# First full version of a four-stage hybrid layer (decay attention, MoE, tanh scan, MoE) in raw Bass, with hand-counted semaphores and a chunked software pipeline

A Trainium2 kernel in raw Bass, reviewed for correctness before it was run.

## The reference

~~~python
import numpy as np
import jax
import jax.numpy as jnp
def _softmax(x, axis=-1):
    return jax.nn.softmax(x, axis=axis)
def _gelu(x):
    return jax.nn.gelu(x, approximate=True)
def _silu(x):
    return jax.nn.silu(x)
def _sigmoid(x):
    return jax.nn.sigmoid(x)
def _layernorm(x, axis=-1, eps=1e-05):
    m = jnp.mean(x, axis=axis, keepdims=True)
    v = jnp.var(x, axis=axis, keepdims=True)
    return (x - m) / jnp.sqrt(v + eps)
def _scatter_add(tgt, idx, src, axis=0):
    return tgt.at[idx].add(src)
def _segment_sum(src, seg, n):
    return jax.ops.segment_sum(src, seg, n)
kernel_name = 'mk_hybrid_d1_jaxref_r8_48d409'
def setup_inputs(seed: int=0):
    np.random.seed(seed)
    _w = jnp.asarray
    def _L0_attn_a_setup():
        import jax, jax.numpy as jnp
        import numpy as np
        GAMMA = 0.9
        SCALE_BASE = 512.0
        def _xpos(x, downscale=False):
            B, L, D = x.shape
            half = D // 2
            scale_vec = (jnp.arange(0, D, 2, dtype=jnp.float32) + 0.4 * D) / (1.4 * D)
            power = jnp.arange(L, dtype=jnp.float32) / SCALE_BASE
            scale = scale_vec[None, :] ** power[:, None]
            if downscale:
                scale = 1.0 / scale
            inv_freq = 1.0 / 10000.0 ** (jnp.arange(half, dtype=jnp.float32) / half)
            sinusoid = jnp.arange(L, dtype=jnp.float32)[:, None] * inv_freq[None, :]
            sin = jnp.repeat(jnp.sin(sinusoid) * scale, 2, axis=-1)
            cos = jnp.repeat(jnp.cos(sinusoid) * scale, 2, axis=-1)
            x_even = x[..., 0::2]
            x_odd = x[..., 1::2]
            rot = jnp.stack((-x_odd, x_even), axis=-1).reshape(x.shape)
            return x * cos + rot * sin
        def _get_D(seq_len):
            n = jnp.arange(seq_len, dtype=jnp.float32)[:, None]
            m = jnp.arange(seq_len, dtype=jnp.float32)[None, :]
            D = GAMMA ** jnp.abs(n - m)
            return D
        key = jax.random.key(seed)
        k1, k2, k3, k4 = jax.random.split(key, 4)
        B, L, H, Dh = (8, 256, 128, 128)
        X = jax.random.normal(k1, (B, L, H), dtype=jnp.float32)
        W_Q = jax.random.normal(k2, (H, Dh), dtype=jnp.float32) / H
        W_K = jax.random.normal(k3, (H, Dh), dtype=jnp.float32) / H
        W_V = jax.random.normal(k4, (H, Dh), dtype=jnp.float32) / H
        return {'X': X, 'W_Q': W_Q, 'W_K': W_K, 'W_V': W_V}
    _L0_attn_a_in = _L0_attn_a_setup()
    def _L0_attn_b_setup():
        import jax, jax.numpy as jnp
        import numpy as np
        DIM = 128
        STATE = 32
        B, S = (4, 512)
        key = jax.random.key(seed)
        ks = jax.random.split(key, 8)
        sc_b = 1.0 / np.sqrt(DIM)
        sc_c = 1.0 / np.sqrt(STATE)
        return {'x': jax.random.normal(ks[0], (B, S, DIM), dtype=jnp.float32), 'A': jax.random.normal(ks[1], (STATE,), dtype=jnp.float32) * 0.02, 'B_w': jax.random.uniform(ks[2], (STATE, DIM), minval=-sc_b, maxval=sc_b), 'B_b': jax.random.uniform(ks[3], (STATE,), minval=-sc_b, maxval=sc_b), 'C_w': jax.random.uniform(ks[4], (DIM, STATE), minval=-sc_c, maxval=sc_c), 'C_b': jax.random.uniform(ks[5], (DIM,), minval=-sc_c, maxval=sc_c), 'D_w': jax.random.uniform(ks[6], (DIM, DIM), minval=-sc_b, maxval=sc_b), 'D_b': jax.random.uniform(ks[7], (DIM,), minval=-sc_b, maxval=sc_b)}
    _L0_attn_b_in = _L0_attn_b_setup()
    def _L0_ffn_setup():
        import jax, jax.numpy as jnp
        import numpy as np
        B, S, D = (4, 64, 128)
        E, K, H = (64, 8, 32)
        ES, HS = (2, 256)
        key = jax.random.key(seed)
        ks = jax.random.split(key, 8)
        scale = 0.02
        rn = lambda k, shape, s: jax.random.normal(k, shape, jnp.float32) * s
        return {'x': rn(ks[0], (B, S, D), 1.0), 'router_w': rn(ks[1], (D, E), scale), 'router_b': jnp.zeros((E,), jnp.float32), 'w1': rn(ks[2], (E, D, H), scale), 'b1': jnp.zeros((E, H), jnp.float32), 'w2': rn(ks[3], (E, H, D), scale), 'b2': jnp.zeros((E, D), jnp.float32), 'sw1': rn(ks[4], (ES, D, HS), scale), 'sb1': jnp.zeros((ES, HS), jnp.float32), 'sw2': rn(ks[5], (ES, HS, D), scale), 'sb2': jnp.zeros((ES, D), jnp.float32)}
    _L0_ffn_in = _L0_ffn_setup()
    _d = {'L0_attn_a_X': _L0_attn_a_in['X'], 'L0_attn_a_W_Q': _L0_attn_a_in['W_Q'], 'L0_attn_a_W_K': _L0_attn_a_in['W_K'], 'L0_attn_a_W_V': _L0_attn_a_in['W_V'], 'L0_attn_b_A': _L0_attn_b_in['A'], 'L0_attn_b_B_w': _L0_attn_b_in['B_w'], 'L0_attn_b_B_b': _L0_attn_b_in['B_b'], 'L0_attn_b_C_w': _L0_attn_b_in['C_w'], 'L0_attn_b_C_b': _L0_attn_b_in['C_b'], 'L0_attn_b_D_w': _L0_attn_b_in['D_w'], 'L0_attn_b_D_b': _L0_attn_b_in['D_b'], 'L0_ffn_router_w': _L0_ffn_in['router_w'], 'L0_ffn_router_b': _L0_ffn_in['router_b'], 'L0_ffn_w1': _L0_ffn_in['w1'], 'L0_ffn_b1': _L0_ffn_in['b1'], 'L0_ffn_w2': _L0_ffn_in['w2'], 'L0_ffn_b2': _L0_ffn_in['b2'], 'L0_ffn_sw1': _L0_ffn_in['sw1'], 'L0_ffn_sb1': _L0_ffn_in['sb1'], 'L0_ffn_sw2': _L0_ffn_in['sw2'], 'L0_ffn_sb2': _L0_ffn_in['sb2']}
    _x0 = _d['L0_attn_a_X']
    _d['L0_attn_a_X'] = jax.random.normal(jax.random.fold_in(jax.random.key(seed), 1), (8, 512, 128), dtype=_x0.dtype)
    del _x0
    return _d
def reference(L0_attn_a_X, L0_attn_a_W_Q, L0_attn_a_W_K, L0_attn_a_W_V, L0_attn_b_A, L0_attn_b_B_w, L0_attn_b_B_b, L0_attn_b_C_w, L0_attn_b_C_b, L0_attn_b_D_w, L0_attn_b_D_b, L0_ffn_router_w, L0_ffn_router_b, L0_ffn_w1, L0_ffn_b1, L0_ffn_w2, L0_ffn_b2, L0_ffn_sw1, L0_ffn_sb1, L0_ffn_sw2, L0_ffn_sb2):
    def _L0_attn_a_ref(X, W_Q, W_K, W_V):
        import jax, jax.numpy as jnp
        import numpy as np
        GAMMA = 0.9
        SCALE_BASE = 512.0
        def _xpos(x, downscale=False):
            B, L, D = x.shape
            half = D // 2
            scale_vec = (jnp.arange(0, D, 2, dtype=jnp.float32) + 0.4 * D) / (1.4 * D)
            power = jnp.arange(L, dtype=jnp.float32) / SCALE_BASE
            scale = scale_vec[None, :] ** power[:, None]
            if downscale:
                scale = 1.0 / scale
            inv_freq = 1.0 / 10000.0 ** (jnp.arange(half, dtype=jnp.float32) / half)
            sinusoid = jnp.arange(L, dtype=jnp.float32)[:, None] * inv_freq[None, :]
            sin = jnp.repeat(jnp.sin(sinusoid) * scale, 2, axis=-1)
            cos = jnp.repeat(jnp.cos(sinusoid) * scale, 2, axis=-1)
            x_even = x[..., 0::2]
            x_odd = x[..., 1::2]
            rot = jnp.stack((-x_odd, x_even), axis=-1).reshape(x.shape)
            return x * cos + rot * sin
        def _get_D(seq_len):
            n = jnp.arange(seq_len, dtype=jnp.float32)[:, None]
            m = jnp.arange(seq_len, dtype=jnp.float32)[None, :]
            D = GAMMA ** jnp.abs(n - m)
            return D
        B, L, H = X.shape
        D = _get_D(L)
        Q = _xpos(X @ W_Q)
        K = _xpos(X @ W_K, downscale=True)
        V = X @ W_V
        scores = jnp.einsum('bqd,bkd->bqk', Q, K)
        p_attn = jax.nn.softmax(scores, axis=-1)
        p_attn = p_attn * D[None, :, :]
        return jnp.einsum('bqk,bkv->bqv', p_attn, V)
    def _L0_attn_b_ref(x, A, B_w, B_b, C_w, C_b, D_w, D_b):
        import jax, jax.numpy as jnp
        import numpy as np
        DIM = 128
        STATE = 32
        B, S = (4, 512)
        Bu = jnp.einsum('bsd,nd->bsn', x, B_w) + B_b
        Du = jnp.einsum('bsd,ed->bse', x, D_w) + D_b
        Aexp = jnp.exp(A)[None, :]
        state0 = jnp.zeros((x.shape[0], A.shape[0]), dtype=x.dtype)
        def step(state, bu_t):
            state = jnp.tanh(state * Aexp + bu_t)
            return (state, state)
        _, states = jax.lax.scan(step, state0, jnp.swapaxes(Bu, 0, 1))
        states = jnp.swapaxes(states, 0, 1)
        y = jnp.einsum('bsn,en->bse', states, C_w) + C_b + Du
        return y
    def _L0_ffn_ref(x, router_w, router_b, w1, b1, w2, b2, sw1, sb1, sw2, sb2):
        import jax, jax.numpy as jnp
        import numpy as np
        B, S, D = (4, 64, 128)
        E, K, H = (64, 8, 32)
        ES, HS = (2, 256)
        b_, s_, d_ = x.shape
        xf = x.reshape(-1, d_)
        probs = jax.nn.softmax(xf @ router_w + router_b, axis=-1)
        tw, ti = jax.lax.top_k(probs, K)
        tw = tw / jnp.sum(tw, axis=-1, keepdims=True)
        def body(acc, p):
            W1, B1, W2, B2, e = p
            h = jax.nn.silu(xf @ W1 + B1) @ W2 + B2
            cw = jnp.sum(jnp.where(ti == e, tw, 0.0), axis=-1)
            return (acc + cw[:, None] * h, None)
        routed, _ = jax.lax.scan(body, jnp.zeros_like(xf), (w1, b1, w2, b2, jnp.arange(w1.shape[0])))
        def shared_mlp(W1, B1, W2, B2):
            return jax.nn.silu(xf @ W1 + B1) @ W2 + B2
        shared = jnp.sum(jax.vmap(shared_mlp)(sw1, sb1, sw2, sb2), axis=0)
        return (routed + shared).reshape(b_, s_, d_)
    x = L0_attn_a_X
    x = x + _L0_attn_a_ref(_layernorm(x, axis=-1), L0_attn_a_W_Q, L0_attn_a_W_K, L0_attn_a_W_V)
    x = x + _L0_ffn_ref(_layernorm(x, axis=-1), L0_ffn_router_w, L0_ffn_router_b, L0_ffn_w1, L0_ffn_b1, L0_ffn_w2, L0_ffn_b2, L0_ffn_sw1, L0_ffn_sb1, L0_ffn_sw2, L0_ffn_sb2)
    x = x + _L0_attn_b_ref(_layernorm(x, axis=-1), L0_attn_b_A, L0_attn_b_B_w, L0_attn_b_B_b, L0_attn_b_C_w, L0_attn_b_C_b, L0_attn_b_D_w, L0_attn_b_D_b)
    x = x + _L0_ffn_ref(_layernorm(x, axis=-1), L0_ffn_router_w, L0_ffn_router_b, L0_ffn_w1, L0_ffn_b1, L0_ffn_w2, L0_ffn_b2, L0_ffn_sw1, L0_ffn_sb1, L0_ffn_sw2, L0_ffn_sb2)
    return x
_drawn_inputs = setup_inputs
def setup_inputs(seed=0):
    import zlib
    import numpy as np
    out = dict(_drawn_inputs(seed))
    spreads = {'L0_ffn_router_b': (0.0, 0.1),
     'L0_ffn_b1': (0.0, 0.8),
     'L0_ffn_b2': (0.0, 0.1),
     'L0_ffn_sb1': (0.0, 0.1),
     'L0_ffn_sb2': (0.0, 0.1)}
    factors = {'L0_attn_a_W_Q': 8.0,
     'L0_attn_a_W_K': 8.0,
     'L0_attn_a_W_V': 8.0,
     'L0_attn_b_A': 6.345,
     'L0_ffn_w1': 7.891,
     'L0_ffn_w2': 7.116}
    for name, (base, spread) in spreads.items():
        noise = np.random.default_rng([zlib.crc32(name.encode()), seed]).standard_normal(out[name].shape)
        drawn = base * np.exp(spread * noise) if base else spread * noise
        out[name] = jnp.asarray(drawn.astype(out[name].dtype))
    for name, factor in factors.items():
        out[name] = (out[name] * factor).astype(out[name].dtype)
    return out
~~~

## The kernel

A first version; none has passed the check yet.

The kernel runs xPos attention batch by batch, keeps all heads in SBUF, and then streams 64-token chunks through MoE, the tanh recurrence and a second MoE in one software pipeline. Iteration `c` runs the first MoE on chunk `c`, the scan on chunk `c-1` and the second MoE on chunk `c-2`. Layer norms, routing, residuals and scan projections go into fixed slots between the expert matmuls. Affine counters (`fills`, `norms`, `job`) and direct expressions in `c` give the pipeline's semaphore targets, so one body serves both the unrolled ends and the `Fori` middle. The expert up-projection uses float32r high and low parts to stay close to fp32.

~~~python
from contextlib import ExitStack
import numpy as np
import concourse.bass as bass
from concourse import mybir
F32 = mybir.dt.float32
F32R = mybir.dt.float32r
ALU = mybir.AluOpType
ACT = mybir.ActivationFunctionType
AX_X = mybir.AxisListType.X
P = 128
NB, L, D = 8, 512, 128
NE, HE = 64, 32
TC = 64
NC = L // TC
G = NB // 2
NS = 4
NR = NE * HE // P
NH = NS + NR
STATE = 32
LAG = 2
NSB = 4
EPS = 1e-5
GAMMA = 0.9
SCALE_BASE = 512.0
STEPS_PER_SLOT = 2
LOWEST = -3.0e38
SIDE = {
    "finish2": (3, NC + 2, 1, 0),
    "prepare2": (2, NC + 1, 2, 1),
    "finish1": (0, NC - 1, 1, 0),
    "prepare1": (-1, NC - 2, 3, 1),
    "scan_out": (1, NC, 0, 1),
    "scan_in": (0, NC - 1, 1, 2),
}
STEADY = (3, NC - 1)
def has(task, c):
    return not isinstance(c, int) or SIDE[task][0] <= c <= SIDE[task][1]
def before(task, c):
    lo, hi = SIDE[task][:2]
    return max(0, min(c - lo, hi - lo + 1)) if isinstance(c, int) else c - lo
def fills(bank, task, c):
    total = 0
    for name, row in SIDE.items():
        if row[2 + bank]:
            total = total + before(name, c) * row[2 + bank]
    for name, row in SIDE.items():
        if name == task:
            break
        if has(name, c):
            total = total + row[2 + bank]
    return total
def norms(task, c):
    order = ("prepare2", "prepare1", "scan_in")
    total = NB
    for name in order:
        total = total + before(name, c)
    for name in order[:order.index(task)]:
        if has(name, c):
            total = total + 1
    return total
def job(second, c):
    if not isinstance(c, int):
        return 2 * c - 2 + second
    first_before = max(0, min(c, NC))
    second_before = max(0, min(c - 2, NC))
    return first_before + second_before + (1 if second and 0 <= c < NC else 0)
def program(nc, X, Wqk, Wv, ropes, Dtab, ident, W1, W2, B1, B2, SB2, RW, RB, Sel, Acol, BwT, Bb, Ck,
            CD, DwT, out):
    ctx = ExitStack()
    with ctx:
        def sb(name, shape, dt=F32):
            return ctx.enter_context(nc.sbuf_tensor(name, shape, dt))
        def sem(name):
            return ctx.enter_context(nc.semaphore(name))
        ps = [ctx.enter_context(nc.psum_tensor(f"bank{i}", [P, 512], F32)) for i in range(8)]
        scores_ps, pT_ps, heads_ps = ps[0:2], ps[2:4], ps[4]
        proj_ps, side_ps = [ps[5], ps[7]], ps[6]
        hid_ps, gate_ps, y_ps, side = ps[0:2], ps[2:4], ps[4:6], ps[6:8]
        wqk = sb("wqk", [P, 4, D])
        wv = sb("wv", [P, D])
        rope = sb("rope", [P, 4, L])
        dtab = sb("dtab", [P, 4, L])
        idn = sb("idn", [P, P])
        w1raw = sb("w1raw", [P, NH * P])
        w1h = sb("w1h", [P, NH * P], F32R)
        w1l = sb("w1l", [P, NH * P], F32R)
        w2 = sb("w2", [P, NH, D])
        b1 = sb("b1", [P, NH])
        b2raw = sb("b2raw", [P, D])
        b2h = sb("b2h", [P, D], F32R)
        b2l = sb("b2l", [P, D], F32R)
        sb2 = sb("sb2", [P, 2])
        sb2sum = sb("sb2sum", [P, 1])
        rw = sb("rw", [P, NE])
        rb = sb("rb", [P, NE])
        selraw = sb("selraw", [P, NR * P])
        sel = sb("sel", [P, NR * P], F32R)
        acol = sb("acol", [P, 1])
        aexp = sb("aexp", [P, 1])
        bwT = sb("bwT", [P, STATE])
        bb = sb("bb", [P, 1])
        ck = sb("ck", [P, G, D])
        cd = sb("cd", [2, D])
        ones2 = sb("ones2", [2, P])
        dwT = sb("dwT", [P, D])
        mhalf = sb("mhalf", [P, 4])
        stats = sb("stats", [P, 4, 6])
        mv = sb("mv", [P, 4, 2])
        veps = sb("veps", [P, 4])
        rstd = sb("rstd", [P, 4])
        xn = sb("xn", [P, 4, D])
        xT = sb("xT", [P, 512])
        xin = sb("xin", [P, 4, D])
        rot = sb("rot", [P, 4, L])
        qT = sb("qT", [P, L])
        kT = sb("kT", [P, L])
        v = sb("v", [P, 4, D])
        nmax = sb("nmax", [P, 4])
        rsum = sb("rsum", [P, 4])
        rinv = sb("rinv", [P, 4])
        p = sb("p", [P, 2, L])
        pd = sb("pd", [P, 4, L])
        heads = sb("heads", [P, NB, L])
        xres = sb("xres", [P, G, D])
        headc = sb("headc", [P, NB, TC])
        x1 = sb("x1", [P, G, D])
        x2 = sb("x2", [P, G, D])
        x2d = sb("x2d", [P, G, D])
        x3 = sb("x3", [P, G, D])
        x3keep = sb("x3keep", [P, G, D])
        fin = sb("fin", [P, G, D])
        xh = [sb(f"xh{i}", [P, 512], F32R) for i in range(2)]
        xl = [sb(f"xl{i}", [P, 512], F32R) for i in range(2)]
        gateT = [sb(f"gateT{i}", [P, 512], F32R) for i in range(2)]
        lg = sb("lg", [P, 2, G, NE])
        top = sb("top", [P, G, 8])
        ex = sb("ex", [P, 2, G, NE])
        gsum = sb("gsum", [P, G])
        ginv = sb("ginv", [P, G])
        gate = sb("gate", [P, G, NE])
        gate2 = sb("gate2", [P, G, 2, NE])
        hid = sb("hid", [P, NSB, 512])
        yT = sb("yT", [P, 512])
        bu = sb("bu", [P, 2, TC])
        st = sb("st", [P, 2, TC])
        u = sb("u", [P, 2])
        w_attn = sem("w_attn")
        w_ffn = sem("w_ffn")
        consts_ready = sem("consts_ready")
        split_hi = sem("split_hi")
        split_done = sem("split_done")
        aexp_ready = sem("aexp_ready")
        x_in = sem("x_in")
        ln_step = sem("ln_step")
        rstd_ready = sem("rstd_ready")
        lnT_ps = sem("lnT_ps")
        xT_ready = sem("xT_ready")
        proj_done = sem("proj_done")
        rot_step = sem("rot_step")
        qk_ready = sem("qk_ready")
        v_ps = sem("v_ps")
        v_ready = sem("v_ready")
        scores_done = sem("scores_done")
        max_ready = sem("max_ready")
        exp_ready = sem("exp_ready")
        norm_step = sem("norm_step")
        pT_done = sem("pT_done")
        pd_ready = sem("pd_ready")
        av_done = sem("av_done")
        heads_ready = sem("heads_ready")
        xres_in = sem("xres_in")
        headc_ready = sem("headc_ready")
        filled = [sem("side0_filled"), sem("side1_filled")]
        emptied = [sem("side0_emptied"), sem("side1_emptied")]
        keep_ready = sem("keep_ready")
        xh_ready = sem("xh_ready")
        xl_ready = sem("xl_ready")
        route_step = sem("route_step")
        gexp_ready = sem("gexp_ready")
        hid_done = sem("hid_done")
        gateb_done = sem("gateb_done")
        silu_ready = sem("silu_ready")
        gated_ready = sem("gated_ready")
        used = sem("used")
        y_done = sem("y_done")
        yT_ready = sem("yT_ready")
        u_ready = sem("u_ready")
        st_ready = sem("st_ready")
        st_zero = sem("st_zero")
        stored = sem("stored")
        ROUTE = 9
        attn_loads = [(wqk[:], Wqk), (wv[:], Wv), (rope[:], ropes), (idn[:], ident), (dtab[:], Dtab)]
        ffn_loads = [(w1raw[:], W1), (w2[:], W2), (b1[:], B1), (b2raw[:], B2), (sb2[:], SB2), (rw[:], RW),
                     (rb[:], RB), (selraw[:], Sel), (acol[:], Acol), (bwT[:], BwT), (bb[:], Bb),
                     (ck[:], Ck), (cd[:], CD), (dwT[:], DwT)]
        ALL_ATTN, ALL_FFN = 16 * len(attn_loads), 16 * len(ffn_loads)
        x_by_batch = X.rearrange("b (k p) d -> b p k d", p=P)
        x_by_chunk = X.rearrange("(k g) (c t) d -> c g t k d", g=2, t=TC)
        out_by_chunk = out.rearrange("(k g) (c t) d -> c g t k d", g=2, t=TC)
        def iterations(eng, body):
            for c in range(-1, STEADY[0]):
                body(c)
            with eng.Fori(*STEADY) as c:
                body(c)
            for c in range(STEADY[1], NC + 3):
                body(c)
        FINISH = 2
        PREP = 3
        SCAN_OUT = 13
        SCAN_IN = 14
        def first_slot(c):
            return (0 <= c < NC) if isinstance(c, int) else True
        def second_slot(c):
            return (2 <= c < NC + 2) if isinstance(c, int) else True
        def scans(c):
            return (1 <= c <= NC) if isinstance(c, int) else True
        def slots(c, main, step, stages):
            for half in (0, 1):
                real = (first_slot, second_slot)[half](c)
                for j in range(NH):
                    at = half * NH + j
                    t = at * STEPS_PER_SLOT
                    if scans(c) and t < TC and step:
                        step(c, t)
                    if real and main:
                        main(half, c, j)
                    for s in range(t + 1, t + STEPS_PER_SLOT):
                        if scans(c) and s < TC and step:
                            step(c, s)
                    stages(half, c, j)
        def stage(half, c, j, task, at, where):
            first = {"finish2": 0, "prepare2": 0, "finish1": 1, "prepare1": 1, "scan_out": 1, "scan_in": 1}
            return half == first[task] and has(task, c) and j == at + where
        block = ctx.enter_context(nc.Block())
        def wait_apart(eng, semaphore, count):
            if not isinstance(count, int):
                count = eng.to_reg(count)
            eng.wait_ge(consts_ready, 1)
            eng.wait_ge(semaphore, count)
        @block.sync
        def _(sp):
            sp.dma_start(xin[:], x_by_batch[0]).then_inc(x_in, 16)
            for dst, src in attn_loads:
                sp.dma_start(dst, src).then_inc(w_attn, 16)
            with sp.Fori(1, NB) as b:
                sp.wait_ge(ln_step, 4 * b)
                sp.dma_start(xin[:], x_by_batch[bass.ds(b, 1)].rearrange("o p k d -> (o p) k d")).then_inc(x_in, 16)
            def body(c):
                if has("finish2", c):
                    sp.wait_ge(emptied[0], fills(0, "finish2", c) + 1)
                    for g in range(2):
                        dst = out_by_chunk[bass.ds(c - 3, 1), g].rearrange("o t k d -> (o t) k d")
                        sp.dma_start(dst, fin[g * TC:(g + 1) * TC]).then_inc(stored, 16)
                if has("prepare1", c):
                    if not isinstance(c, int) or c >= 0:
                        sp.wait_ge(emptied[0], fills(0, "prepare1", c - 1) + 1)
                    for g in range(2):
                        src = x_by_chunk[bass.ds(c + 1, 1), g].rearrange("o t k d -> (o t) k d")
                        sp.dma_start(xres[g * TC:(g + 1) * TC], src).then_inc(xres_in, 16)
            iterations(sp, body)
            sp.wait_ge(stored, 32 * NC)
        @block.gpsimd
        def _(pool):
            nc.gpsimd.memset(mhalf[:], -0.5)
            nc.gpsimd.memset(ones2[:], 1.0)
            nc.gpsimd.memset(st[:, :, TC - 1], 0.0).then_inc(consts_ready, 1)
            def inv_std(n):
                pool.wait_ge(ln_step, 4 * n + 3)
                nc.gpsimd.tensor_tensor(rstd[:], veps[:], mhalf[:], ALU.pow).then_inc(rstd_ready, 1)
            def rotated(b):
                for i, dst in enumerate((qT, kT)):
                    pool.wait_ge(rot_step, 4 * b + 2 * i + 2)
                    nc.gpsimd.tensor_tensor(dst[:], rot[:, 2 * i], rot[:, 2 * i + 1], ALU.add).then_inc(qk_ready, 1)
            pool.wait_ge(consts_ready, 1)
            inv_std(0)
            pool.wait_ge(w_ffn, ALL_FFN)
            nc.gpsimd.tensor_scalar(w1h[:], w1raw[:], 1.0, 0.0, ALU.mult, ALU.add)
            nc.gpsimd.tensor_scalar(b2h[:], b2raw[:], 1.0, 0.0, ALU.mult, ALU.add)
            nc.gpsimd.tensor_scalar(sel[:], selraw[:], 1.0, 0.0, ALU.mult, ALU.add).then_inc(split_hi, 1)
            rotated(0)
            with pool.Fori(1, NB) as b:
                inv_std(b)
                rotated(b)
            def stages(half, c, j):
                for i, task in enumerate(("prepare1", "prepare2")):
                    if stage(half, c, j, task, PREP, 1):
                        inv_std(norms(task, c))
                    if stage(half, c, j, task, PREP, 4):
                        wait_apart(pool, emptied[0], fills(0, task, c) + (2 if i == 0 else 1))
                        nc.gpsimd.tensor_scalar(xh[i][:], xT[:], 1.0, 0.0, ALU.mult, ALU.add).then_inc(xh_ready, 1)
                if stage(half, c, j, "scan_in", SCAN_IN, 0):
                    inv_std(norms("scan_in", c))
            iterations(pool, lambda c: slots(c, None, None, stages))
        @block.scalar
        def _(act):
            def attend_exp(b, i):
                act.wait_ge(max_ready, 4 * b + i + 1)
                if i >= 2 or not isinstance(b, int) or b > 0:
                    act.wait_ge(pT_done, 4 * b + i - 1)
                nc.scalar.activation(p[:, i % 2], scores_ps[i % 2][:], ACT.Exp, bias=nmax[:, i:i + 1],
                                     accum_out=rsum[:, i:i + 1]).then_inc(exp_ready, 1)
            def copy_xT(b):
                act.wait_ge(lnT_ps, b + 1)
                nc.scalar.copy(xT[:], side_ps[:]).then_inc(xT_ready, 1)
            def copy_v(b):
                act.wait_ge(v_ps, b + 1)
                nc.scalar.copy(v[:].rearrange("p k d -> p (k d)"), side_ps[:]).then_inc(v_ready, 1)
            def copy_heads(b):
                act.wait_ge(av_done, b + 1)
                dst = heads[:, bass.ds(b, 1)].rearrange("p o t -> p (o t)")
                nc.scalar.copy(dst, heads_ps[:]).then_inc(heads_ready, 1)
            for dst, src in ffn_loads:
                act.dma_start(dst, src).then_inc(w_ffn, 16)
            copy_xT(0)
            copy_v(0)
            def attention(b, more):
                for i in range(4):
                    attend_exp(b, i)
                if more:
                    copy_xT(b + 1)
                copy_heads(b)
                if more:
                    copy_v(b + 1)
            attention(0, True)
            with act.Fori(1, NB - 1) as b:
                attention(b, True)
            attention(NB - 1, False)
            act.wait_ge(w_ffn, ALL_FFN)
            nc.scalar.activation(aexp[:], acol[:], ACT.Exp).then_inc(aexp_ready, 1)
            def main(half, c, j):
                n = job(half, c) * NH + j
                act.wait_ge(hid_done, n + 1)
                if not isinstance(n, int) or n >= NSB:
                    act.wait_ge(used, n - NSB + 1)
                nc.scalar.activation(hid[:, j % NSB], hid_ps[j % 2][:], ACT.Silu, bias=b1[:, j:j + 1]).then_inc(silu_ready, 1)
            def step(c, t):
                act.wait_ge(u_ready, (c - 1) * TC + t + 1)
                nc.scalar.activation(st[:, :, t], u[:], ACT.Tanh).then_inc(st_ready, 1)
            def stages(half, c, j):
                for i, task in enumerate(("finish1", "finish2")):
                    if stage(half, c, j, task, FINISH, 0):
                        n = job(0, c) if i == 0 else job(1, c - 1)
                        act.wait_ge(y_done, n + 1)
                        nc.scalar.activation(yT[:], y_ps[i][:], ACT.Identity, bias=sb2sum[:]).then_inc(yT_ready, 1)
                for i, task in enumerate(("prepare1", "prepare2")):
                    first = 1 if i == 0 else 0
                    if i == 0 and stage(half, c, j, task, PREP, 0):
                        if isinstance(c, int) and c < 0:
                            act.wait_ge(heads_ready, NB)
                        else:
                            act.wait_ge(filled[0], fills(0, task, c - 1) + 1)
                        src = heads[:, :, bass.ds((c + 1) * TC, TC)]
                        nc.scalar.copy(headc[:], src).then_inc(headc_ready, 1)
                    if stage(half, c, j, task, PREP, 3):
                        act.wait_ge(filled[0], fills(0, task, c) + first + 1)
                        nc.scalar.copy(xT[:], side[0][:]).then_inc(emptied[0], 1)
                    if stage(half, c, j, task, PREP, 6):
                        act.wait_ge(route_step, job(i, c + 1 - i) * ROUTE + 3)
                        nc.scalar.activation(ex[:], lg[:], ACT.Exp).then_inc(gexp_ready, 1)
                    if stage(half, c, j, task, PREP, 8):
                        act.wait_ge(filled[0], fills(0, task, c) + first + 2)
                        nc.scalar.copy(gateT[i][:], side[0][:]).then_inc(emptied[0], 1)
                if stage(half, c, j, "scan_in", SCAN_IN, 2):
                    act.wait_ge(filled[0], fills(0, "scan_in", c) + 1)
                    nc.scalar.copy(xT[:], side[0][:]).then_inc(emptied[0], 1)
            iterations(act, lambda c: slots(c, main, step, stages))
        @block.vector
        def _(dve):
            def ln_stats(n, x):
                for k in range(4):
                    last = nc.vector.bn_stats(stats[:, k], x[:, k])
                last.then_inc(ln_step, 1)
                wait_apart(dve, ln_step, 4 * n + 1)
                for k in range(4):
                    last = nc.vector.bn_aggr(mv[:, k], stats[:, k])
                last.then_inc(ln_step, 1)
                dve.wait_ge(ln_step, 4 * n + 2)
                nc.vector.tensor_scalar(veps[:], mv[:, :, 1], EPS, None, ALU.add).then_inc(ln_step, 1)
            def ln_apply(n, x):
                dve.wait_ge(rstd_ready, n + 1)
                for k in range(4):
                    last = nc.vector.tensor_scalar(xn[:, k], x[:, k], mv[:, k, 0:1], rstd[:, k:k + 1],
                                                   ALU.subtract, ALU.mult)
                last.then_inc(ln_step, 1)
            def rotate(b, i):
                dve.wait_ge(proj_done, 2 * b + i + 1)
                if not isinstance(b, int) or b > 0:
                    dve.wait_ge(qk_ready, 2 * b + i - 1)
                for h in range(2):
                    nc.vector.tensor_tensor(rot[:, 2 * i + h], proj_ps[h][:], rope[:, 2 * i + h], ALU.mult).then_inc(rot_step, 1)
            def neg_max(b, i):
                dve.wait_ge(scores_done, 4 * b + i + 1)
                nc.vector.tensor_reduce(nmax[:, i:i + 1], scores_ps[i % 2][:], AX_X, ALU.max, negate=True).then_inc(max_ready, 1)
            def normalise(b, i):
                dve.wait_ge(exp_ready, 4 * b + i + 1)
                nc.vector.reciprocal(rinv[:, i:i + 1], rsum[:, i:i + 1]).then_inc(norm_step, 1)
                dve.wait_ge(norm_step, 8 * b + 2 * i + 1)
                nc.vector.tensor_scalar(p[:, i % 2], p[:, i % 2], rinv[:, i:i + 1], None, ALU.mult).then_inc(norm_step, 1)
            def decay(b, i):
                dve.wait_ge(pT_done, 4 * b + i + 1)
                if i == 0 and (not isinstance(b, int) or b > 0):
                    dve.wait_ge(av_done, b)
                cols = slice(i * P, (i + 1) * P)
                nc.vector.tensor_tensor(pd[:, :, cols], pT_ps[i % 2][:].rearrange("p (k q) -> p k q", k=4),
                                        dtab[:, :, cols], ALU.mult).then_inc(pd_ready, 1)
            def attention(b, more):
                neg_max(b, 0)
                neg_max(b, 1)
                if more:
                    dve.wait_ge(x_in, 16 * (b + 2))
                    ln_stats(b + 1, xin)
                neg_max(b, 2)
                normalise(b, 0)
                neg_max(b, 3)
                normalise(b, 1)
                if more:
                    ln_apply(b + 1, xin)
                decay(b, 0)
                normalise(b, 2)
                decay(b, 1)
                normalise(b, 3)
                if more:
                    rotate(b + 1, 0)
                decay(b, 2)
                decay(b, 3)
                if more:
                    rotate(b + 1, 1)
            dve.wait_ge(x_in, 16)
            ln_stats(0, xin)
            ln_apply(0, xin)
            dve.wait_ge(w_attn, ALL_ATTN)
            rotate(0, 0)
            rotate(0, 1)
            dve.wait_ge(split_hi, 1)
            nc.vector.tensor_tensor(w1l[:], w1raw[:], w1h[:].bitcast(F32), ALU.subtract)
            nc.vector.tensor_tensor(b2l[:], b2raw[:], b2h[:].bitcast(F32), ALU.subtract)
            nc.vector.tensor_tensor(sb2sum[:], sb2[:, 0:1], sb2[:, 1:2], ALU.add).then_inc(split_done, 1)
            attention(0, True)
            with dve.Fori(1, NB - 1) as b:
                attention(b, True)
            attention(NB - 1, False)
            dve.wait_ge(aexp_ready, 1)
            def main(half, c, j):
                if j < NS:
                    return
                n = job(half, c) * NH + j
                r = job(half, c) * NR + j - NS
                dve.wait_ge(silu_ready, n + 1)
                dve.wait_ge(gateb_done, r + 1)
                nc.vector.tensor_tensor(hid[:, j % NSB], gate_ps[j % 2][:], hid[:, j % NSB], ALU.mult).then_inc(gated_ready, 1)
            def step(c, t):
                s = (c - 1) * TC + t
                if t == 0:
                    dve.wait_ge(emptied[1], fills(1, "scan_in", c - 1) + 1)
                if not isinstance(s, int) or s > 0:
                    dve.wait_ge(st_ready, s)
                nc.vector.scalar_tensor_tensor(u[:], st[:, :, (t - 1) % TC], aexp[:], bu[:, :, t],
                                               ALU.mult, ALU.add).then_inc(u_ready, 1)
            def flat(x):
                return x[:].rearrange("p k d -> p (k d)")
            def spread(cols, n):
                return cols.broadcast_to([P, G, n])
            def stages(half, c, j):
                for i, task in enumerate(("finish1", "finish2")):
                    if stage(half, c, j, task, FINISH, 0):
                        dve.wait_ge(filled[0], fills(0, task, c) + 1)
                        if i == 0:
                            nc.vector.tensor_tensor(flat(x2), side[0][:], flat(x1), ALU.add).then_inc(emptied[0], 1)
                        else:
                            if not isinstance(c, int) or c > 3:
                                dve.wait_ge(stored, 32 * (c - 3))
                            nc.vector.tensor_tensor(flat(fin), side[0][:], flat(x3keep), ALU.add).then_inc(emptied[0], 1)
                for i, task in enumerate(("prepare1", "prepare2")):
                    x = (x1, x3keep)[i]
                    u1 = fills(1, task, c)
                    if stage(half, c, j, task, PREP, 1):
                        if i == 0:
                            u0 = fills(0, task, c)
                            dve.wait_ge(filled[0], u0 + 1)
                            dve.wait_ge(xres_in, 32 * (c + 2))
                            if has("finish1", c):
                                dve.wait_ge(emptied[0], fills(0, "finish1", c) + 1)
                            nc.vector.tensor_tensor(flat(x1), side[0][:], flat(xres), ALU.add).then_inc(emptied[0], 1)
                            dve.wait_ge(emptied[0], u0 + 1)
                        else:
                            dve.wait_ge(emptied[1], fills(1, "scan_out", c - 1) + 1)
                            if has("finish2", c):
                                dve.wait_ge(emptied[0], fills(0, "finish2", c) + 1)
                            nc.vector.tensor_copy(flat(x3keep), flat(x3)).then_inc(keep_ready, 1)
                            dve.wait_ge(keep_ready, c - 1)
                        ln_stats(norms(task, c), x)
                    if stage(half, c, j, task, PREP, 2):
                        ln_apply(norms(task, c), x)
                    q = job(i, c + 1 - i)
                    r = q * ROUTE
                    if stage(half, c, j, task, PREP, 4):
                        dve.wait_ge(filled[1], u1 + 1)
                        nc.vector.tensor_tensor(lg[:, 0], side[1][:, 0:G * NE].rearrange("p (k e) -> p k e", k=G),
                                                rb[:].rearrange("p (o e) -> p o e", o=1).broadcast_to([P, G, NE]),
                                                ALU.add).then_inc(emptied[1], 1)
                        wait_apart(dve, emptied[1], u1 + 1)
                        for k in range(G):
                            last = nc.vector.max(top[:, k], lg[:, 0, k])
                        last.then_inc(route_step, 1)
                        wait_apart(dve, route_step, r + 1)
                        for k in range(G):
                            last = nc.vector.match_replace(lg[:, 1, k], top[:, k], lg[:, 0, k], LOWEST)
                        last.then_inc(route_step, 1)
                        dve.wait_ge(route_step, r + 2)
                        for h in range(2):
                            last = nc.vector.tensor_tensor(lg[:, h], lg[:, h], spread(top[:, :, 0:1], NE), ALU.subtract)
                        last.then_inc(route_step, 1)
                        dve.wait_ge(xh_ready, q + 1)
                        nc.vector.tensor_tensor(xl[i][:], xT[:], xh[i][:].bitcast(F32), ALU.subtract).then_inc(xl_ready, 1)
                    if stage(half, c, j, task, PREP, 7):
                        dve.wait_ge(gexp_ready, q + 1)
                        nc.vector.tensor_tensor(gate[:], ex[:, 0], ex[:, 1], ALU.subtract).then_inc(route_step, 1)
                        dve.wait_ge(route_step, r + 4)
                        nc.vector.tensor_reduce(gsum[:], gate[:], AX_X, ALU.add).then_inc(route_step, 1)
                        dve.wait_ge(route_step, r + 5)
                        nc.vector.reciprocal(ginv[:], gsum[:]).then_inc(route_step, 1)
                        dve.wait_ge(route_step, r + 6)
                        nc.vector.tensor_tensor(gate[:], gate[:], spread(ginv[:].rearrange("p (k o) -> p k o", o=1), NE), ALU.mult).then_inc(route_step, 1)
                        dve.wait_ge(route_step, r + 7)
                        nc.vector.tensor_copy(gate2[:, :, 0].bitcast(F32R), gate[:]).then_inc(route_step, 1)
                        dve.wait_ge(route_step, r + 8)
                        nc.vector.tensor_tensor(gate2[:, :, 1].bitcast(F32R), gate[:], gate2[:, :, 0], ALU.subtract).then_inc(route_step, 1)
                if stage(half, c, j, "scan_out", SCAN_OUT, 0):
                    dve.wait_ge(filled[1], fills(1, "scan_out", c) + 1)
                    nc.vector.tensor_tensor(flat(x3), side[1][:], flat(x2d), ALU.add).then_inc(emptied[1], 1)
                if stage(half, c, j, "scan_in", SCAN_IN, 0):
                    dve.wait_ge(emptied[0], fills(0, "finish1", c) + 1)
                    ln_stats(norms("scan_in", c), x2)
                if stage(half, c, j, "scan_in", SCAN_IN, 1):
                    ln_apply(norms("scan_in", c), x2)
                if stage(half, c, j, "scan_in", SCAN_IN, 3):
                    dve.wait_ge(filled[1], fills(1, "scan_in", c) + 1)
                    nc.vector.tensor_scalar(bu[:].rearrange("p g t -> p (g t)"), side[1][:, 0:2 * TC], bb[:], None,
                                            ALU.add).then_inc(emptied[1], 1)
                if stage(half, c, j, "scan_in", SCAN_IN, 4):
                    dve.wait_ge(filled[1], fills(1, "scan_in", c) + 2)
                    nc.vector.tensor_tensor(flat(x2d), side[1][:], flat(x2), ALU.add).then_inc(emptied[1], 1)
            iterations(dve, lambda c: slots(c, main, step, stages))
        @block.tensor
        def _(pe):
            def transpose4(dst, parts):
                for k in range(4):
                    last = nc.tensor.transpose(dst[:, k * P:(k + 1) * P], parts(k), idn[:])
                return last
            def transposed_x(b):
                pe.wait_ge(ln_step, 4 * b + 4)
                if not isinstance(b, int) or b > 0:
                    pe.wait_ge(v_ready, b)
                transpose4(side_ps, lambda k: xn[:, k]).then_inc(lnT_ps, 1)
            def project(b, i):
                if i == 0:
                    pe.wait_ge(xT_ready, b + 1)
                if not isinstance(b, int) or b > 0 or i > 0:
                    pe.wait_ge(rot_step, 4 * b + 2 * i)
                for h in range(2):
                    last = nc.tensor.matmul(proj_ps[h][:], wqk[:, 2 * i + h], xT[:], start=True, stop=True)
                last.then_inc(proj_done, 1)
            def values(b):
                pe.wait_ge(xT_ready, b + 1)
                for k in range(4):
                    last = nc.tensor.matmul(side_ps[:, k * P:(k + 1) * P], xT[:, k * P:(k + 1) * P], wv[:],
                                            start=True, stop=True)
                last.then_inc(v_ps, 1)
            def score(b, i):
                if i == 0:
                    pe.wait_ge(qk_ready, 2 * b + 2)
                if i >= 2:
                    pe.wait_ge(exp_ready, 4 * b + i - 1)
                nc.tensor.matmul(scores_ps[i % 2][:], qT[:, i * P:(i + 1) * P], kT[:], start=True, stop=True).then_inc(scores_done, 1)
            def weights(b, i):
                pe.wait_ge(norm_step, 8 * b + 2 * i + 2)
                if i >= 2:
                    pe.wait_ge(pd_ready, 4 * b + i - 1)
                transpose4(pT_ps[i % 2], lambda k: p[:, i % 2, k * P:(k + 1) * P]).then_inc(pT_done, 1)
            def attend(b):
                pe.wait_ge(pd_ready, 4 * b + 4)
                pe.wait_ge(v_ready, b + 1)
                if not isinstance(b, int) or b > 0:
                    pe.wait_ge(heads_ready, b)
                for k in range(4):
                    last = nc.tensor.matmul(heads_ps[:], v[:, k], pd[:, k], start=(k == 0), stop=(k == 3))
                last.then_inc(av_done, 1)
            def attention(b, more):
                for i in range(4):
                    score(b, i)
                weights(b, 0)
                weights(b, 1)
                if more:
                    transposed_x(b + 1)
                    project(b + 1, 0)
                weights(b, 2)
                weights(b, 3)
                if more:
                    project(b + 1, 1)
                attend(b)
                if more:
                    values(b + 1)
            pe.wait_ge(w_attn, ALL_ATTN)
            transposed_x(0)
            project(0, 0)
            project(0, 1)
            values(0)
            attention(0, True)
            with pe.Fori(1, NB - 1) as b:
                attention(b, True)
            attention(NB - 1, False)
            pe.wait_ge(split_done, 1)
            pe.wait_ge(consts_ready, 1)
            def second_product(half, c, j):
                q = job(half, c)
                if j < NS:
                    pe.wait_ge(silu_ready, q * NH + j + 1)
                else:
                    pe.wait_ge(gated_ready, q * NR + j - NS + 1)
                nc.tensor.matmul(y_ps[half][:], w2[:, j], hid[:, j % NSB], start=(j == 0), stop=False).then_inc(used, 1)
                if j == NH - 1:
                    nc.tensor.matmul(y_ps[half][:], b2l[:], gateT[half][:], start=False, stop=False)
                    nc.tensor.matmul(y_ps[half][:], b2h[:], gateT[half][:], start=False, stop=True).then_inc(y_done, 1)
            def main(half, c, j):
                q = job(half, c)
                n = q * NH + j
                r = q * NR + j - NS
                if j == 0:
                    pe.wait_ge(xl_ready, q + 1)
                if not isinstance(n, int) or n >= 2:
                    pe.wait_ge(silu_ready, n - 1)
                cols = slice(j * P, (j + 1) * P)
                nc.tensor.matmul(hid_ps[j % 2][:], w1l[:, cols], xh[half][:], start=True, stop=False)
                nc.tensor.matmul(hid_ps[j % 2][:], w1h[:, cols], xl[half][:], start=False, stop=False)
                nc.tensor.matmul(hid_ps[j % 2][:], w1h[:, cols], xh[half][:], start=False, stop=True).then_inc(hid_done, 1)
                if j >= NS:
                    if j == NS:
                        task, at = (("prepare1", c - 1), ("prepare2", c))[half]
                        pe.wait_ge(emptied[0], fills(0, task, at) + (3 if half == 0 else 2))
                    if not isinstance(r, int) or r >= 2:
                        pe.wait_ge(gated_ready, r - 1)
                    g = j - NS
                    nc.tensor.matmul(gate_ps[j % 2][:], sel[:, g * P:(g + 1) * P], gateT[half][:],
                                     start=True, stop=True).then_inc(gateb_done, 1)
                if j >= LAG:
                    second_product(half, c, j - LAG)
            def fill(bank, task, c, k):
                n = fills(bank, task, c) + k
                if not isinstance(n, int) or n > 0:
                    pe.wait_ge(emptied[bank], n)
            def stages(half, c, j):
                before_c = c if half else c - 1
                if (first_slot if half else second_slot)(before_c) and j < LAG:
                    if not (isinstance(before_c, int) and before_c < 0):
                        second_product(1 - half, before_c, NH - LAG + j)
                for i, task in enumerate(("finish1", "finish2")):
                    if stage(half, c, j, task, FINISH, 0):
                        pe.wait_ge(yT_ready, (job(0, c) if i == 0 else job(1, c - 1)) + 1)
                        fill(0, task, c, 0)
                        transpose4(side[0], lambda k: yT[:, k * P:(k + 1) * P]).then_inc(filled[0], 1)
                for i, task in enumerate(("prepare1", "prepare2")):
                    k0 = 1 if i == 0 else 0
                    if i == 0 and stage(half, c, j, task, PREP, 1):
                        pe.wait_ge(headc_ready, c + 2)
                        fill(0, task, c, 0)
                        transpose4(side[0], lambda k: headc[:, 2 * k:2 * k + 2].rearrange("p g t -> p (g t)")).then_inc(filled[0], 1)
                    if stage(half, c, j, task, PREP, 3):
                        pe.wait_ge(ln_step, 4 * norms(task, c) + 4)
                        fill(0, task, c, k0)
                        transpose4(side[0], lambda k: xn[:, k]).then_inc(filled[0], 1)
                    if stage(half, c, j, task, PREP, 4):
                        pe.wait_ge(emptied[0], fills(0, task, c) + k0 + 1)
                        fill(1, task, c, 0)
                        for k in range(G):
                            last = nc.tensor.matmul(side[1][:, k * NE:(k + 1) * NE], xT[:, k * P:(k + 1) * P], rw[:],
                                                    start=True, stop=True)
                        last.then_inc(filled[1], 1)
                    if stage(half, c, j, task, PREP, 8):
                        pe.wait_ge(route_step, (job(i, c + 1 - i) + 1) * ROUTE)
                        fill(0, task, c, k0 + 1)
                        transpose4(side[0], lambda k: gate2[:, k].rearrange("p h e -> p (h e)")).then_inc(filled[0], 1)
                if stage(half, c, j, "scan_out", SCAN_OUT, 0):
                    pe.wait_ge(st_ready, c * TC)
                    fill(1, "scan_out", c, 0)
                    for k in range(G):
                        last = nc.tensor.matmul(side[1][:, k * P:(k + 1) * P], st[:].rearrange("p g t -> p (g t)"),
                                                ck[:, k], start=True, stop=True)
                    last.then_inc(filled[1], 1)
                if stage(half, c, j, "scan_in", SCAN_IN, 2):
                    pe.wait_ge(ln_step, 4 * norms("scan_in", c) + 4)
                    fill(0, "scan_in", c, 0)
                    transpose4(side[0], lambda k: xn[:, k]).then_inc(filled[0], 1)
                if stage(half, c, j, "scan_in", SCAN_IN, 3):
                    pe.wait_ge(emptied[0], fills(0, "scan_in", c) + 1)
                    fill(1, "scan_in", c, 0)
                    for k in range(G):
                        last = nc.tensor.matmul(side[1][k * STATE:(k + 1) * STATE, 0:P], bwT[:], xT[:, k * P:(k + 1) * P],
                                                start=True, stop=True)
                    last.then_inc(filled[1], 1)
                if stage(half, c, j, "scan_in", SCAN_IN, 4):
                    fill(1, "scan_in", c, 1)
                    for k in range(G):
                        dst = side[1][:, k * P:(k + 1) * P]
                        nc.tensor.matmul(dst, xT[:, k * P:(k + 1) * P], dwT[:], start=True, stop=False)
                        last = nc.tensor.matmul(dst, ones2[:], cd[:], start=False, stop=True)
                    last.then_inc(filled[1], 1)
            iterations(pe, lambda c: slots(c, main, None, stages))
def tables():
    half = D // 2
    f = np.float32
    scale_vec = (np.arange(0, D, 2, dtype=f) + f(0.4 * D)) / f(1.4 * D)
    power = np.arange(L, dtype=f) / f(SCALE_BASE)
    scale = (scale_vec[None, :] ** power[:, None]).astype(f)
    inv_freq = (f(1.0) / f(10000.0) ** (np.arange(half, dtype=f) / f(half))).astype(f)
    angle = np.arange(L, dtype=f)[:, None] * inv_freq[None, :]
    sign = np.where(np.arange(D) % 2 == 0, f(-1), f(1))[None, :]
    rows = []
    for s in (scale, f(1.0) / scale):
        rows.append(np.repeat(np.cos(angle) * s, 2, axis=-1).T)
        rows.append((np.repeat(np.sin(angle) * s, 2, axis=-1) * sign).T)
    ropes = np.ascontiguousarray(np.stack(rows, axis=1), dtype=f)
    k = np.arange(L).reshape(4, P).T[:, :, None]
    decay = (GAMMA ** np.abs(k - np.arange(L)[None, None, :])).astype(f)
    sel = np.zeros((P, NR, P), f)
    for j in range(NR):
        for m in range(P):
            e = j * (P // HE) + m // HE
            sel[e, j, m] = sel[NE + e, j, m] = 1.0
    return ropes, decay, np.eye(P, dtype=f), sel.reshape(P, NR * P)
def kernel(**inputs):
    import concourse.bacc as bacc
    from concourse.bass_utils import run_bass_kernel_spmd
    a = {k.replace("L0_", ""): np.asarray(v) for k, v in inputs.items()}
    swap = np.arange(D) ^ 1
    wq, wk = a["attn_a_W_Q"], a["attn_a_W_K"]
    ropes, decay, eye, sel = tables()
    ck = np.zeros((P, G, D), np.float32)
    for k in range(G):
        ck[k * STATE:(k + 1) * STATE, k] = a["attn_b_C_w"].T
    w1 = np.concatenate([a["ffn_sw1"].transpose(1, 0, 2).reshape(D, NS * P),
                         a["ffn_w1"].transpose(1, 0, 2).reshape(D, NR * P)], axis=1)
    w2 = np.concatenate([a["ffn_sw2"].reshape(NS, P, D), a["ffn_w2"].reshape(NR, P, D)]).transpose(1, 0, 2)
    b1 = np.concatenate([a["ffn_sb1"].reshape(NS, P), a["ffn_b1"].reshape(NR, P)]).T
    arrays = {
        "X": a["attn_a_X"],
        "Wqk": np.stack([wq, wq[:, swap], wk, wk[:, swap]], axis=1),
        "Wv": a["attn_a_W_V"], "ropes": ropes, "Dtab": decay, "ident": eye,
        "W1": w1, "W2": w2, "B1": b1, "B2": np.concatenate([a["ffn_b2"]] * 2), "SB2": a["ffn_sb2"].T,
        "RW": a["ffn_router_w"], "RB": np.tile(a["ffn_router_b"][None], (P, 1)), "Sel": sel,
        "Acol": np.tile(a["attn_b_A"], G)[:, None], "BwT": a["attn_b_B_w"].T,
        "Bb": np.tile(a["attn_b_B_b"], G)[:, None], "Ck": ck,
        "CD": np.stack([a["attn_b_C_b"], a["attn_b_D_b"]]), "DwT": a["attn_b_D_w"].T,
    }
    arrays = {k: np.ascontiguousarray(x) for k, x in arrays.items()}
    nc = bacc.Bacc("TRN2", target_bir_lowering=False, num_devices=1)
    aps = [nc.dram_tensor(k, x.shape, F32, kind="ExternalInput").ap() for k, x in arrays.items()]
    out = nc.dram_tensor("out", (NB, L, D), F32, kind="ExternalOutput").ap()
    program(nc, *aps, out)
    r = run_bass_kernel_spmd(nc, [arrays], core_ids=[0])
    return r.results[0]["out"]
~~~

## The check

The check is the build for the chip, then a run in the instruction-level simulator with its race detector on. The run must end, and the outputs must be finite and agree with the reference within bounds. The ways it can end:

A. it passes
B. a data race: two accesses to the same memory (SBUF, PSUM or DRAM) that nothing orders, a PSUM bank conflict among them
C. a semaphore race: a wait that different increments can meet, or an increment or clear that is not ordered with a wait and can change what the wait sees
D. deadlock or hang: instructions wait on each other for ever, whether the build finds the cycle, the simulator stops, or the run times out
E. NaN or inf turns up in an output or on the way
F. wrong values: finite, but they differ from the reference by more than the check allows
G. a read of memory that was never written or still holds another tile's data, or an access out of bounds
H. the build refuses the kernel: no space, an operand or instruction that the hardware rules do not allow, or a check of the builder such as low-precision accumulation
I. the chip stops the program with an error

## The review, before the run

**Counters.** `STEADY = (3, 7)`, and every task in `SIDE` exists for c = 3..6.
- Bank 0 fills before c = 3 are 2 (prepare2), 3 (finish1), 12 (prepare1) and 3 (scan_in), which make 20. The affine form gives 0+2+3+12+3 = 20.
- The risky call is `fills(0, "prepare1", c - 1)` at register c = 3. There `before("finish2", 2)` is -1, but `has` is always true for a register and adds 1 back, so the sum is right.
- `job` agrees at the seams. `job(1, c-1)` at c = 3 is 3 in both forms, and `job(0, c+1)` at c = 6 is 12 in both.
- `norms` runs 8..31 in the order DVE executes: prepare2, prepare1, scan_in.
- `ROUTE = 9` matches three increments at PREP+4 and six at PREP+7.
- `stored` ends at 8·32 = 256, which is the final SP wait.

**Side banks.** `emptied[0]` is incremented by both ACT and DVE. Each PE fill waits for all earlier empties through `fill`, and each empty waits for its fill, so the increments form one chain. Slot order (2, 4, 6, 11, 16) matches the order of `SIDE`.

**Expert pipeline.**
- `hid_ps` is reused after `silu_ready >= n-1`, and `gate_ps` after `gated_ready >= r-1`.
- `hid` is reused after `used >= n-3`. The two tail products run in the next half's slots 0 and 1, before that job's slots 2 and 3 need them.
- `y_ps[half]` restarts only after PE has waited for `yT_ready`.
- `gateT`, `xh` and `xl` are rewritten only behind later PE fills.

**Attention to MoE handover of banks.** `attend` waits for `pd_ready` and `v_ready`, `score` waits for `qk_ready`, and the first side fill waits for `headc_ready`, which follows the last `heads_ready`. All eight banks are free by then.

**Shared SBUF.**
- `xT` has readers on PE, Pool and DVE. Pool's read is closed by `xh_ready`. DVE's is closed by `xl_ready`, or by the later `ln_step` before scan_in.
- `rstd`, `veps` and `mv` are closed by the `ln_step`/`rstd_ready` chain.
- `gate2` is rewritten after DVE has seen a later fill.
- `x1`, `x2`, `x2d`, `x3` and `x3keep` are DVE-only, and each read after write passes through a wait. This matters because program order alone does not make VectorE read-after-write safe (Trainium skill, VectorE page).

**Scan.** `u` and `st` alternate through `u_ready` and `st_ready`. Step 63 falls in half 1, slot 11, before `SCAN_OUT = 13`. The next chunk's step 0 waits for a bank 1 empty whose fill comes after PE read `st`. The initial column 63 is memset.

**Deadlock.** Every stage wait points to an earlier slot, or to an engine that reaches the same slot without waiting back. In attention, `project(b+1, 0)` needs `copy_xT`, which needs the fourth exp. That exp needs nothing of PE later than `weights(b, 1)`, which is already issued.

**Values.** The swapped columns with signed sine reproduce the rotation. `Dtab` is indexed key by query. `ex[0] - ex[1]` leaves exactly the top eight, since exp of about -3e38 is 0. The hi and lo gates are summed by `sel` and by the doubled `B2`. Chunk layout `(g t), k` with batch 2k+g matches `headc`, `X` and `out`. The router stays in fp32. Near-tied experts are a small exposure.

**PSUM.** Each matmul group stays in one bank, and accumulating groups sharing a bank run one after another. The four scan outputs start at partitions 0, 32, 64 and 96, which the Trainium skill's TensorE page lists as legal. VectorE takes one PSUM input at most.

**Space.** About 179,000 bytes per partition, below the roughly 208 KiB usable (Trainium skill, SBUF page). All eight banks and 46 semaphores are used.

**Least trust.** What the builder accepts: the 32-row outputs of `bwT`, float32r producers on Pool, `(o p)` merging of a size-one dynamic dimension, and the many register-valued waits. `wait_apart` suggests some wait forms need special handling.

Chances: A 62, B 9, C 4, D 5, E 2, F 6, G 2, H 9, I 1.

Forecast: A

## The result

The version passed the check.

## Why

The version passed, and it is the only run shown. No part was left out in any other run, so each "would have" or "could" below is reasoning from the code, not run.

**Register and integer counters.** The middle trips use affine forms and the ends use clamped ones. They agree because `STEADY = (3, NC - 1)` covers c = 3..6, exactly the trips in which every task of `SIDE` exists. Before c = 3, bank 0 has 20 fills in both forms. The shifted call `fills(0, "prepare1", c - 1)` at c = 3 also agrees. The clamped form at 2 gives 0+2+3+9+2 = 16, and the affine form gives (-1+1)+(0+2)+(2+1)+9+2 = 16. Extending the loop to c = 7 would have run `prepare1` for a chunk 8 that does not exist.

**One side bank, two draining engines.** ACT and DVE both increment `emptied[0]`, which could have let the wrong increment meet a wait. `fill` waits with `pe.wait_ge(emptied[bank], n)` for every earlier drain, and each drain waits for its own `filled` count. Only one fill is therefore open per bank. Waiting for n - 1 would have let PE overwrite a bank still being read, and `fill` itself would no longer have ordered the two engines' increments.

**`xT`, with readers on PE, Pool and DVE.** ACT rewrites it only after a new PE fill. Pool's read is closed by `dve.wait_ge(xh_ready, q + 1)`, and DVE's own read comes before its later `ln_step` increments. PE waits for `4 * norms(task, c) + 4` before that fill. Without the `xh_ready` wait, DVE could read `xh` early and Pool's read of `xT` would lose this link to the next write.

**Hidden slots.** ACT waits `act.wait_ge(used, n - NSB + 1)`. `used` rises in job order because the two tail products run in slots 0 and 1 of the next half, before that half's first product in slot 2. With a wait one lower, the overwrite would have rested on `hid_done` and PE's program order alone: PE issues the up-projection of job slot n after product n - 3.

**Open PSUM groups.** `y_ps[half]` stays open over 22 matmuls, but no other group uses that bank meanwhile. In the last scan projection each column block is started and finished before the next one starts. A start clears the accumulate bits of the whole bank in the quadrants it writes, here all four, so on a chip issuing four starts and then four `ones2` matmuls would have made the first three bias matmuls overwrite their blocks.

**Scan.** Step 63 is in half 1, slot 11, before `SCAN_OUT = 13`. PE still waits `pe.wait_ge(st_ready, c * TC)`. The next chunk's step 0 waits for a bank 1 drain whose fill follows PE's read of `st`.

**DMA counts.** `fin` is rewritten after `stored >= 32 * (c - 3)`, which is every store issued so far. No later store can help fill that count. `xres` is reloaded only after DVE's read in the trip before.

**Top eight.** `match_replace` puts `LOWEST` in one copy, at the chosen experts alone, so `ex[:, 0] - ex[:, 1]` is exactly zero for every expert not chosen.

**Not settled.** The pass shows that the builder took the 32-row outputs, the float32r writes and the register waits. It does not show why `wait_apart` puts a wait on `consts_ready` first, whether the low parts of the float32r split were needed, or how much margin the output or the router had.

## On a chip

No chip run is shown, so timing is open, and so is whether ScalarE's table functions and float32r products match the simulator closely enough to keep near-tied experts in the same order. The ordering argument rests on the code and should not depend on engine speed; the point about numerics rests on nothing shown.

## The review in hindsight

The forecast was right. The deciding step was working the counters out at the seam, above all `fills(0, "prepare1", c - 1)` at register c = 3, where -1 from `before` is cancelled by the 1 from `has`. The second was seeing that fills and drains of bank 0 form one chain, which closed the semaphore race on `emptied[0]`.

There is one small error. "All eight banks and 46 semaphores are used" is not so: 46 are made, but `st_zero` is never incremented or waited on. It does no harm.

The review also passed lightly over single increments that stand for several instructions. Three memsets precede `consts_ready`, and three Pool writes precede `split_hi`. PE's use of the `w_ffn` loads hangs on the chain `w_ffn`, `split_hi`, `split_done`. These hold, but a line each would have closed them.

The least-trusted place was builder acceptance, which reading alone could not close. The nine points on H were fair for that reason.

## What to carry to other kernels

When one loop body serves both unrolled ends and a register loop, evaluate every counter at the first and last register trip in both forms, including calls with a shifted argument such as `c - 1`.

When two engines increment one semaphore, look for the wait that allows only one open turn at a time. For a buffer with several readers, follow each reader on its own to the next write.

In a shared PSUM bank, check that one accumulation group finishes before the next one starts.
